# A change to a kernel

A Trainium2 kernel in raw Bass. Each change is traced through the code before it is run; then its result is given, and at the end why.

## The inputs

From the reference program:

~~~python
kernel_name = 'mk_adj_preln_d2_adj_r2_0a3ae3'
_drawn_inputs = setup_inputs
def setup_inputs(seed: int=0):
    np.random.seed(seed)
    _w = jnp.asarray
    def _rec_inputs():
        import jax
        import jax.numpy as jnp
        _gk = jax.random.key(seed)
        x = -9.806e-05 + 1 * jax.random.normal(jax.random.fold_in(_gk, 1), (4096, 64), jnp.float32)
        _a = jax.random.bernoulli(jax.random.fold_in(_gk, 2), 0.000976562, (4096, 4096))
        _a = jnp.logical_or(_a, jnp.swapaxes(_a, -1, -2))
        _a = jnp.logical_or(_a, jnp.eye(4096, dtype=bool))
        adj = _a.astype(jnp.int32)
        return (x, adj)
    x, adj = _rec_inputs()
    def _L0_gnn_setup():
        import jax, jax.numpy as jnp
        import numpy as np
        ALPHA = 0.2
        NEG_BIG = -9000000000000000.0
        key = jax.random.key(seed)
        k1, k2, k3, k4, k5 = jax.random.split(key, 5)
        N, M, F_in, F_out = (4096, 4096, 64, 64)
        item_embs = jax.random.normal(k1, (N, F_in), dtype=jnp.float32)
        entity_embs = jax.random.normal(k2, (M, F_in), dtype=jnp.float32)
        adj = jax.random.randint(k3, (N, M), 0, 2, dtype=jnp.int32)
        W = jax.random.normal(k4, (F_in, F_out), dtype=jnp.float32)
        a = jax.random.normal(k5, (2 * F_out, 1), dtype=jnp.float32)
        return {'item_embs': item_embs, 'entity_embs': entity_embs, 'adj': adj, 'W': W, 'a': a}
    _L0_gnn_all = _L0_gnn_setup()
    _L0_gnn_in = {k: v for k, v in _L0_gnn_all.items() if k in ('entity_embs', 'W', 'a')}
    del _L0_gnn_all
    def _L1_gnn_setup():
        import jax, jax.numpy as jnp
        import numpy as np
        N = 8192
        D = 64
        key = jax.random.key(seed)
        kx, ka = jax.random.split(key)
        x = jax.random.normal(kx, (N, D), dtype=jnp.float32)
        adj = jax.random.randint(ka, (N, N), 0, 2, dtype=jnp.int32)
        return {'x': x, 'adj': adj}
    _L1_gnn_all = _L1_gnn_setup()
    _L1_gnn_in = {k: v for k, v in _L1_gnn_all.items() if k in ()}
    del _L1_gnn_all
    return {'x': x, 'adj': adj, 'L0_gnn_entity_embs': _L0_gnn_in['entity_embs'], 'L0_gnn_W': _L0_gnn_in['W'], 'L0_gnn_a': _L0_gnn_in['a']}
def setup_inputs(seed=0):
    import zlib
    import numpy as np
    out = dict(_drawn_inputs(seed))
    spreads = {}
    factors = {}
    for name, (base, spread) in spreads.items():
        noise = np.random.default_rng([zlib.crc32(name.encode()), seed]).standard_normal(out[name].shape)
        drawn = base * np.exp(spread * noise) if base else spread * noise
        out[name] = jnp.asarray(drawn.astype(out[name].dtype))
    for name, factor in factors.items():
        out[name] = (out[name] * factor).astype(out[name].dtype)
    return out
~~~

## The kernel

This version passes the check below. Parts that the changes do not touch are left out, as marked.

~~~python
from contextlib import ExitStack
import concourse.bass as bass
from concourse import mybir
P = 128
F32 = mybir.dt.float32
BF16 = mybir.dt.bfloat16
FP8 = mybir.dt.float8e4
I32 = mybir.dt.int32
U16 = mybir.dt.uint16
U8 = mybir.dt.uint8
ALU = mybir.AluOpType
ACT = mybir.ActivationFunctionType
X = mybir.AxisListType.X
ALPHA = 0.2
EPS = 1e-5
HALF = 512
SUB = HALF // P
HALVES = (1, 1, 2, 2, 2)
CHUNK = 2048
RING = 22
YS = 4
LANDS = 3
TWO = 36
EARLY = 11
RATE = 1.6
LEAD = RING - 1
KC = 32
STEPS = 18
SHIFT = 13
BASE = 6
ROUND = 1.5 * 2.0 ** 23
FLOOR = 16.0
ORDER = ((0, 0), (0, 1), (1, 0), (1, 1), (2, 0), (2, 1), (3, 0), (3, 1), (0, 2), (0, 3), (1, 2), (1, 3),
         (2, 2), (2, 3), (3, 2), (3, 3), (0, 4), (0, 5), (1, 4), (1, 5), (2, 4), (2, 5), (3, 4), (3, 5),
         (0, 6), (0, 7), (1, 6), (1, 7), (2, 6), (2, 7), (3, 6), (3, 7))
PIECE_AT = (78, 82, 88, 92, 98, 102, 108, 112, 118, 122, 128, 132, 136, 140, 144, 148, 152, 156)
PIECES = len(PIECE_AT)
VISITS = (1, 3, 5, 7, 9)
OPENS = (0, 2, 4, 6, 8, 10, 12, 14, 16)
SHARED = 12
def graph_layers(nc, adj_t, xt, ent, w_t, a_cols, eye, out, edges_dram, part_dram, N, M, D):
    NB = len(HALVES)
    NH = N // HALF
    NP = NH // 2
    NT = M // P
    IT = N // P
    NQ = NT // 4
    first = [sum(HALVES[:b]) for b in range(NB + 1)]
    chunk0 = [f * NQ for f in first]
    NC = chunk0[NB]
    STEPS_ALL = NB * NT
    def width(b):
        return HALVES[b] * HALF
    def tiles(b):
        return 4 // HALVES[b]
    def block_of(q):
        return max(b for b in range(NB) if chunk0[b] <= q)
    def step_of(p):
        b = block_of(p)
        return b * NT + (p - chunk0[b]) * tiles(b)
    def step_past(p):
        return step_of(p) + tiles(block_of(p))
    def slot(q):
        return q % LANDS if q < TWO else q % 2
    def uses(q):
        return sum(slot(r) == slot(q) for r in range(q + 1))
    def before(q):
        return max([r for r in range(q) if slot(r) == slot(q)], default=None)
    def code_at(q):
        p = (q - EARLY) / RATE
        if p < 0:
            return -1
        if p >= chunk0[2]:
            p = q - LEAD
            return step_past(p) - 1
        return step_of(int(p)) + int((p - int(p)) * tiles(block_of(int(p))))
    def sum_at(b, k):
        n = code_at(chunk0[b] + (k + 1) * HALVES[b] - 1) + 2
        return max(n, read_at(b - 1) + 2) if b >= 2 else n
    def read_at(b):
        return sum_at(b, NQ - 1) + 1
    TURN = [read_at(b + 1) - b * NT + d for b, d in ((0, 2), (1, 2), (2, 1), (3, 1))]
    LARGEST = [t + 2 for t in TURN]
    SHIFTS = [t + 3 for t in TURN]
    VROWS = [SHIFTS[0] + 2, SHIFTS[1] + 1, SHIFTS[2] + 1, SHIFTS[3] + 1]
    SROWS = [(11,), (17, 21), (16, 18), (16, 18)]
    FIN = [dict(inv=1, bc=3, t=4, e=7, xc=10, sq=11, var=13, vs=14, h=17, hi=18, mid=21)]
    FIN += [dict(inv=0, bc=2, t=3, e=5, xc=7, sq=8, var=9, vs=10, h=12, hi=13, mid=14)] * (NB - 2)
    LONE_AT = 6
    ctx = ExitStack()
    with ctx:
        def sb(name, shape, dt):
            return ctx.enter_context(nc.sbuf_tensor(name, shape, dt))
        def ps(name, shape, dt=F32):
            return ctx.enter_context(nc.psum_tensor(name, shape, dt))
        def sem(name):
            return ctx.enter_context(nc.semaphore(name))
# ... lines 98 to 101 left out
        s8b = sb("s8b", [P, 2, 2 * HALF], F32)
        vx = sb("vx", [P, 2, 2 * HALF], BF16)
        gmax = sb("gmax", [P, 2 * HALF], F32)
        xs = sb("xs", [P, NP, HALF], F32)
        h0 = sb("h0", [P, NP, HALF], F32)
        enta = sb("enta", [P, NT, D + 1], F32)
        h3 = sb("h3", [P, IT, 3 * D], BF16)
        gtab = sb("gtab", [P, NT, KC], BF16)
        num = sb("num", [P, HALF], F32)
        ta = sb("ta", [P, HALF], F32)
        tm = sb("tm", [P, HALF], F32)
        rs = sb("rs", [P, HALF], F32)
        rows = sb("rows", [P, HALF], F32)
        mats = sb("mats", [P, 4, P], F32)
        eyeb = sb("eyeb", [P, P], BF16)
# ... lines 117 to 151 left out
        mean2 = mean.rearrange("p (s d) -> p s d", s=2)[:, :, 0]
        inv = rows[D:P]
        lone = rows[0:3].bitcast(BF16)
        prod = am[:, 16:20].rearrange("p c n -> p (c n)").bitcast(F32)[:, 0:NT * D].rearrange(
            "p (t d) -> p t d", d=D)
# ... lines 157 to 159 left out
        def ring_slot(v):
            return (v - 24 + chunk0[NB - 1]) % RING
        def edges(v):
            if v < SHARED:
                flat = land[:, 2, v % 2 * 1024:(v % 2 + 1) * 1024].bitcast(U8)
            elif v < 18:
                k = v - SHARED
                flat = land[:, k // 2, k % 2 * 1024:(k % 2 + 1) * 1024].bitcast(U8)
            else:
                flat = am[:, ring_slot(v)].bitcast(U8)
            return flat.rearrange("p (t i) -> p t i", t=4)
# ... lines 171 to 176 left out
        rowp = pa[:, 3]
        def acc(h):
            return pb[:, h % 3]
        def gather(v):
            p = ORDER[v][0]
            return pb[:, 3] if v <= VISITS[-1] else (pb[:, 2], pb[:, 3], pa[:, 0], pa[:, 1])[p]
        def bank_s(b, i):
            return (rowp, turned)[i]
        def bank_t(b, i):
            return (turned, rowp)[i]
# ... lines 187 to 196 left out
        consts = sem("consts")
        zeroed = sem("zeroed")
        eyeb_ready = sem("eyeb_ready")
        dve_chain = sem("dve_chain")
        pool_chain = sem("pool_chain")
# ... lines 202 to 226 left out
        srow_ps = sem("srow_ps")
        s8_ready = sem("s8_ready")
        coded = sem("coded")
        masked = sem("masked")
        g_done = sem("g_done")
        gmax_ready = sem("gmax_ready")
        gt_ps = sem("gt_ps")
        um_ready = sem("um_ready")
        vd_ready = sem("vd_ready")
        vrow_ps = sem("vrow_ps")
        vx_ready = sem("vx_ready")
        lone_ready = sem("lone_ready")
        am_ready = sem("am_ready")
        y_made = sem("y_made")
        exp_done = sem("exp_done")
        pv_done = sem("pv_done")
        num_sb = sem("num_sb")
        inv_sb = sem("inv_sb")
        inv_ps = sem("inv_ps")
        t_ready = sem("t_ready")
        neg_ready = sem("neg_ready")
        expm_ready = sem("expm_ready")
        c_ready = sem("c_ready")
        xc_ps = sem("xc_ps")
        sq_ready = sem("sq_ready")
        var_ps = sem("var_ps")
        relu_ready = sem("relu_ready")
        var_sb = sem("var_sb")
        rstd_ready = sem("rstd_ready")
        hh_ready = sem("hh_ready")
        hn_ps = sem("hn_ps")
        hi_ready = sem("hi_ready")
        rest_ready = sem("rest_ready")
        mid_ready = sem("mid_ready")
        h_ready = sem("h_ready")
# ... lines 262 to 264 left out
        def unit_of(j):
            return max(b for b in range(NB) if first[b] <= j) + 1
        def lanes(b):
            return slice(first[b] % 2 * D, first[b] % 2 * D + HALVES[b] * D)
        def pair(b):
            return first[b] // 2
        def halved(b):
            at = slice(first[b] * SUB, first[b + 1] * SUB)
            return rs[:, 0:HALVES[b] * SUB * D].rearrange("p (t d) -> p t d", d=D), at
        block = ctx.enter_context(nc.Block())
        @block.sync
        def _(sp):
            sp.dma_start(wt_sb[:], w_t).then_inc(ld_w, 16)
            sp.dma_start(a_sb[:], a_cols).then_inc(ld_w, 16)
            sp.dma_start(enta[:], ent).then_inc(ld_ent, 16)
            sp.dma_start(mats[:], eye).then_inc(ld_eye, 16)
            sp.dma_start(xs[:], xt).then_inc(ld_x, 16)
            def store(q):
                sp.wait_ge(coded, q + 1)
                sp.dma_start(edges_dram[:, q * CHUNK:(q + 1) * CHUNK], code[:, slot(q)]).then_inc(stored[slot(q)], 16)
            def load_edges(v):
                p, j = ORDER[v]
                if v < 2:
                    sp.wait_ge(coded, TWO)
                elif v < SHARED:
                    sp.wait_ge(piece_done, v - 1)
                elif v < 16:
                    sp.wait_ge(coded, NC)
                elif v < 18:
                    sp.wait_ge(piece_done, v - 5)
                elif v < 24:
                    sp.wait_ge(y_made, (NB - 1) * NT)
                else:
                    sp.wait_ge(y_made, step_past(48 + v - 24))
                if p == 0:
                    for h in range(2):
                        q = chunk0[h] + j
                        sp.wait_ge(stored[slot(q)], 16 * uses(q))
                        sp.dma_start(edges(v)[:, :, h * HALF:(h + 1) * HALF],
                                     edges_dram[:, q * CHUNK:(q + 1) * CHUNK].rearrange("p (t i) -> p t i", t=4)
                                     ).then_inc(edges_in[v], 16)
                else:
                    q = chunk0[p + 1] + 2 * j
                    for r in (q, q + 1):
                        sp.wait_ge(stored[slot(r)], 16 * uses(r))
                    sp.dma_start(edges(v), edges_dram[:, q * CHUNK:(q + 2) * CHUNK].rearrange("p (t i) -> p t i", t=4)
                                 ).then_inc(edges_in[v], 16)
            v = 0
            for q in range(NC):
                if q == TWO + 2:
                    store(TWO - 1)
                if before(q) is not None:
                    store(before(q))
                sp.dma_start(land[:, slot(q)], adj_t[q]).then_inc(landed[slot(q)], 16)
                while q >= TWO + 2 and v < SHARED and code_at(before(q)) >= PIECE_AT[v] - 9 and (
                        v < 2 or code_at(before(q)) >= PIECE_AT[v - 2] + 5):
                    load_edges(v)
                    v += 1
            for q in range(NC - 2, NC):
                store(q)
            for w in range(v, len(ORDER)):
                load_edges(w)
            sp.wait_ge(ev_stored, 16 * len(VISITS))
            sp.wait_ge(y_made, step_past(58))
            sp.dma_start(parts, part_dram).then_inc(parts_in, 16)
            for k in range(LANDS):
                sp.wait_ge(stored[k], 16 * sum(slot(q) == k for q in range(NC)))
        @block.gpsimd
        def _(pool):
            g = nc.gpsimd
            steps = [0]
            def link(ins):
                steps[0] += 1
                ins.then_inc(pool_chain, 1)
                pool.wait_ge(pool_chain, steps[0])
            g.iota(krow[:], [[1, KC]], base=0, channel_multiplier=0,
                   allow_small_or_imprecise_dtypes=True).then_inc(consts, 1)
            for k in range(P // KC):
                link(g.iota(wk[k * KC:(k + 1) * KC], [[0, 1]], base=1, channel_multiplier=1,
                            allow_small_or_imprecise_dtypes=True))
            g.tensor_scalar(wk[:], wk[:], float(STEPS), 0.0, ALU.mult, ALU.add).then_inc(consts, 1)
            g.memset(onesf[:], 1.0).then_inc(consts, 1)
            g.memset(onesb[:], 1.0).then_inc(consts, 1)
            g.memset(unit[:], 1.0).then_inc(consts, 1)
            g.memset(mhalf[:], -0.5).then_inc(consts, 1)
            g.memset(rows[:], 0.0).then_inc(zeroed, 1)
            g.memset(num[:], 0.0).then_inc(zeroed, 1)
            pool.wait_ge(consts, 6)
            pool.wait_ge(w1_sb, 1)
            g.tensor_tensor(w8[:], onesf[:], w1c[:].to_broadcast([P, P]), ALU.mult).then_inc(w8_ready, 1)
            pool.wait_ge(ld_eye, 16)
            link(g.tensor_tensor(w8s[:], w1c[:].to_broadcast([P, 2]), mean2, ALU.mult))
            g.tensor_scalar(w8s[:], w8s[:], float(D), 0.0, ALU.mult, ALU.add).then_inc(w8_ready, 1)
            def spread_out(p):
                pool.wait_ge(var0_sb, min(p, 1) + 1)
                link(g.tensor_scalar(rstd0[:, p], rstd0[:, p], 1.0, EPS, ALU.mult, ALU.add))
                link(g.tensor_tensor(rstd0[:, p], rstd0[:, p], mhalf[:], ALU.pow))
                g.tensor_tensor(yp[:, p].rearrange("p (t k) -> p t k", k=P),
                                eyef.unsqueeze(1).to_broadcast([P, 2 * SUB, P]),
                                rstd0[:, p].unsqueeze(2).to_broadcast([P, 2 * SUB, P]), ALU.mult).then_inc(sd_ready, 1)
            spread_out(0)
            pool.wait_ge(ld_ent, 16)
            w = NT // 2
            link(g.tensor_tensor(epart, enta[:, 0:w], enta[:, w:2 * w], ALU.add))
            while w > 2:
                w //= 2
                link(g.tensor_tensor(epart[:, 0:w], epart[:, 0:w], epart[:, w:2 * w], ALU.add))
            g.tensor_tensor(epart[:, 0], epart[:, 0], epart[:, 1], ALU.add).then_inc(epart_ready, 1)
            for p in range(1, NP):
                spread_out(p)
            pool.wait_ge(esum_sb, 1)
            def third(k, dst):
                return g.tensor_tensor(dst, esp[:, 0], eyef[:, k:k + 1].to_broadcast([P, D + 1]), ALU.mult)
            link(g.tensor_copy(esp[:, 0], esum[:, 0]))
            link(g.tensor_tensor(esum[:, 0], esum[:, 0], esp[:, 0], ALU.subtract))
            link(third(0, esp[:, 1]))
            link(g.tensor_copy(esp[:, 0], esum[:, 0]))
            link(g.tensor_tensor(esum[:, 0], esum[:, 0], esp[:, 0], ALU.subtract))
            link(third(1, esum[:, 1]))
            link(g.tensor_tensor(esp[:, 1], esp[:, 1], esum[:, 1], ALU.add))
            link(g.tensor_copy(esp[:, 0], esum[:, 0]))
            link(third(2, esum[:, 1]))
            g.tensor_tensor(esp[:, 1], esp[:, 1], esum[:, 1], ALU.add).then_inc(esp_ready, 1)
            def lone_rows(b):
                pool.wait_ge(vx_ready, first[b + 1])
                if b >= 1:
                    pool.wait_ge(pv_done, (b - 1) * NT + LONE_AT + 2)
                g.tensor_scalar(lone[:, 0:width(b)], vx[0:3, b % 2, 0:width(b)], -2.0 ** 126 * (1 - 2.0 ** -9), None,
                                ALU.is_le).then_inc(lone_ready, 1)
            def finish(b):
                p, r = pair(b), lanes(b)
                pool.wait_ge(t_ready, b + 1)
                link(g.tensor_tensor(ta[:], ta[:], h0[:, p], ALU.add))
                g.tensor_scalar(tm[:], ta[:], 0.0, None, ALU.min).then_inc(neg_ready, 1)
                link(g.tensor_scalar(ta[:], ta[:], 0.0, None, ALU.max))
                pool.wait_ge(expm_ready, b + 1)
                link(g.tensor_tensor(ta[:], ta[:], tm[:], ALU.add))
                g.tensor_tensor(xs[r, p], ta[r], xs[r, p], ALU.add).then_inc(c_ready, 1)
                pool.wait_ge(var_sb, b + 1)
                link(g.tensor_scalar(rstd[:], rstd[:], 1.0, EPS, ALU.mult, ALU.add))
                link(g.tensor_tensor(rstd[:], rstd[:], mhalf[:], ALU.pow))
                g.tensor_scalar(rstd[:], rstd[:], 0.5, 0.0, ALU.mult, ALU.add).then_inc(rstd_ready, 1)
                hh, at = halved(b)
                pool.wait_ge(hi_ready, b + 1)
                g.tensor_tensor(hh, hh, h3[:, at, 0:D], ALU.subtract).then_inc(rest_ready, 1)
                pool.wait_ge(mid_ready, b + 1)
                g.tensor_tensor(h3[:, at, 2 * D:3 * D], hh, h3[:, at, D:2 * D], ALU.subtract).then_inc(h_ready, 1)
            pool.wait_ge(zeroed, 2)
            lone_rows(0)
            for b in range(NB):
                if b + 1 < NB:
                    lone_rows(b + 1)
                finish(b)
        @block.scalar
        def _(act):
            sc = nc.scalar
            act.wait_ge(wrow_ps, 1)
            sc.copy(wrow[:], turned[:, 0:D]).then_inc(wrow_sb, 1)
            sc.activation(w1c[:], turned[:, D:D + 1], ACT.Copy, scale=1 - ALPHA).then_inc(w1_sb, 1)
            act.wait_ge(ld_eye, 16)
            sc.copy(eyeb[:], eyef).then_inc(eyeb_ready, 1)
            sc.activation(eye2[:], eyef, ACT.Copy, scale=2.0).then_inc(eyeb_ready, 1)
            def mask(q):
                act.wait_ge(coded, q + 1)
                if q == 15:
                    act.wait_ge(wrow_ps, 1)
                if q == 16:
                    act.wait_ge(tb_ready, 1)
                    act.wait_ge(esum_ps, 1)
                if q >= RING:
                    act.wait_ge(y_made, step_past(q - RING))
                sc.activation(am[:, q % RING], code[:, slot(q)], ACT.Sign).then_inc(masked, 1)
            def s_rows(b, h):
                i = h - first[b]
                act.wait_ge(srow_ps, h + 1)
                if b >= 2 and i == 0:
                    act.wait_ge(y_made, (b - 1) * NT)
                sc.copy(s8b[:, b % 2, i * HALF:(i + 1) * HALF], bank_s(b, i)).then_inc(s8_ready, 1)
            def v_rows(b, h):
                i = h - first[b]
                act.wait_ge(vrow_ps, h + 1)
                if b >= 2 and i == 0:
                    act.wait_ge(am_ready, chunk0[b - 1])
                    act.wait_ge(lone_ready, b - 1)
                sc.copy(vx[:, b % 2, i * HALF:(i + 1) * HALF], bank_s(b, i)).then_inc(vx_ready, 1)
            def numerator(h):
                b = max(b for b in range(NB) if first[b] <= h)
                act.wait_ge(pv_done, (b + 1) * NT)
                if b >= 1:
                    act.wait_ge(t_ready, b)
                else:
                    act.wait_ge(zeroed, 2)
                s = h % 2 * D
                sc.copy(num[s:s + D], acc(h)[0:D, :]).then_inc(num_sb, 1)
            def negatives(b):
                act.wait_ge(neg_ready, b + 1)
                sc.activation(tm[:], tm[:], ACT.Exp).then_inc(expm_ready, 1)
            def squares(b):
                act.wait_ge(xc_ps, b + 1)
                sc.activation(tm[:], turned, ACT.Square).then_inc(sq_ready, 1)
                sc.activation(ta[:], turned, ACT.Relu).then_inc(relu_ready, 1)
            def variances(b):
                act.wait_ge(var_ps, b + 1)
                if b >= 1:
                    act.wait_ge(hh_ready, b)
                sc.copy(rstd[:], rowp[:, 0:2 * SUB]).then_inc(var_sb, 1)
            def highs(b):
                hh, at = halved(b)
                act.wait_ge(hh_ready, b + 1)
                sc.copy(h3[:, at, 0:D], hh).then_inc(hi_ready, 1)
            def middles(b):
                hh, at = halved(b)
                act.wait_ge(rest_ready, b + 1)
                sc.copy(h3[:, at, D:2 * D], hh).then_inc(mid_ready, 1)
            def move_out(k):
                act.wait_ge(piece_done, VISITS[k] + 1)
                if k == 0:
                    act.wait_ge(stored[2], 16 * sum(slot(q) == 2 for q in range(NC)))
                else:
                    act.wait_ge(ev_stored, 16 * k)
                sc.copy(ev, pb[:, 3]).then_inc(ev_ready, 1)
                act.wait_ge(ev_ready, k + 1)
                act.dma_start(part_dram[:, k], ev).then_inc(ev_stored, 16)
            for p in range(NP):
                act.wait_ge(x0_ps, p + 1)
                sc.activation(yp[:, p, 0:HALF], pb[:, p], ACT.Square).then_inc(x0_sq, 1)
                sc.activation(h0[:, p], pb[:, p], ACT.Relu).then_inc(x0_relu, 1)
            def variances0(k, pairs):
                act.wait_ge(var0_ps, k)
                sc.copy(rstd0[:, pairs].rearrange("p u (s c) -> p u c s", s=2),
                        rowp[:, pairs.start * 2 * SUB:pairs.stop * 2 * SUB].rearrange("p (u c s) -> p u c s", c=SUB, s=2)
                        ).then_inc(var0_sb, 1)
# ... lines 497 to 502 left out
            act.wait_ge(esum_ps, 1)
            sc.copy(esum[:, 0], turned[:, 2 * D:3 * D + 1]).then_inc(esum_sb, 1)
            mask(NQ)
            v_rows(0, 0)
# ... lines 507 to 509 left out
            for n in range(STEPS_ALL):
                b, jt = n // NT, n % NT
                act.wait_ge(y_made, n + 1)
                y = yp[:, n % YS, 0:width(b)]
                sc.activation(y, y, ACT.Exp, bias=tbias[:, jt:jt + 1]).then_inc(exp_done, 1)
                if b >= 1:
                    f = FIN[b - 1]
                    for h in range(first[b - 1], first[b]):
                        if jt == f["inv"] + h - first[b - 1]:
                            numerator(h)
                    if jt == f["e"]:
# ... lines 521 to 538 left out
                for q in range(EARLY, NC):
                    if code_at(q) + 1 == n:
                        mask(q)
            for h in range(first[NB - 1], NH):
                numerator(h)
            negatives(NB - 1)
# ... lines 545 to 553 left out
        def _(dve):
            v = nc.vector
            steps = [0]
            def link(ins):
                steps[0] += 1
                ins.then_inc(dve_chain, 1)
                dve.wait_ge(dve_chain, steps[0])
            def codes(q):
                dve.wait_ge(landed[slot(q)], 16 * uses(q))
                if before(q) is not None:
                    dve.wait_ge(stored[slot(q)], 16 * (uses(q) - 1))
                    dve.wait_ge(masked, before(q) + 1)
                v.tensor_scalar(code[:, slot(q)], land[:, slot(q)], 2.0, 64.0, ALU.min, ALU.mult
                                ).then_inc(coded, 1)
            def normed(p):
                dve.wait_ge(rstd0_ps, p + 1)
                dve.wait_ge(x0_relu, p + 1)
                v.tensor_tensor(h0[:, p], h0[:, p], pb[:, p], ALU.mult).then_inc(h0_ready, 1)
# ... lines 572 to 576 left out
            link(v.tensor_reduce(tcol[:], prod, X, ALU.add))
            v.tensor_reduce(m2[:, 0:1], tcol[:], X, ALU.max)
            link(v.tensor_reduce(m2[:, 2:3], tcol[:], X, ALU.min))
            v.tensor_scalar(m2[:, 1:2], m2[:, 2:3], -1.0, None, ALU.mult).then_inc(m2_ready, 1)
            v.tensor_scalar(t8neg[:], tcol[:], ALPHA - 1.0, None, ALU.mult)
            codes(0)
            dve.wait_ge(m2t_ps, 1)
            link(v.tensor_reduce(r2[:], turned[0:2, 2 * P:3 * P], X, ALU.max))
            v.tensor_scalar(d2[:], eyef[0:2, 0:2], r2[:], None, ALU.mult).then_inc(d2_ready, 1)
            codes(1)
            dve.wait_ge(lim_ps, 1)
            link(v.tensor_copy(lim[:, 0:2], turned[:, 3 * P:3 * P + 2]))
            link(v.tensor_tensor(lim[:, 2:3], lim[:, 0:1], lim[:, 1:2], ALU.add))
            link(v.tensor_scalar(lim[:, 2:3], lim[:, 2:3], 1e-30, None, ALU.max))
            link(v.reciprocal(lim[:, 3:4], lim[:, 2:3]))
            link(v.tensor_scalar(lim[:, 4:5], lim[:, 3:4], KC - 1.0, None, ALU.mult))
            link(v.tensor_scalar(kq[:, 0], tcol[:], lim[:, 1:2], lim[:, 4:5], ALU.add, ALU.mult))
            link(v.tensor_scalar(kq[:, 1], kq[:, 0], ROUND, None, ALU.add))
            link(v.tensor_scalar(kq[:, 2], kq[:, 1], ROUND, None, ALU.subtract))
            link(v.tensor_tensor(kq[:, 3], kq[:, 0], kq[:, 2], ALU.subtract))
            link(v.tensor_scalar(kq[:, 1], kq[:, 3], 0.5, float(STEPS), ALU.add, ALU.mult))
            link(v.tensor_scalar(kq[:, 0], kq[:, 1], ROUND, None, ALU.add))
            link(v.tensor_scalar(kq[:, 1], kq[:, 0], ROUND, None, ALU.subtract))
            v.tensor_scalar(pw[:], kq[:, 1], SHIFT * 2.0 ** 23, BASE * 2.0 ** 23, ALU.mult, ALU.add)
            dve.wait_ge(consts, 6)
# ... lines 602 to 605 left out
            codes(2)
            link(v.tensor_scalar(lim[:, 5:6], lim[:, 2:3], 1.0 / ((KC - 1.0) * STEPS), None, ALU.mult))
            link(v.tensor_scalar(lim[:, 6:7], lim[:, 5:6], -1.5 * STEPS + 0.5 - BASE / SHIFT + 0.05, None, ALU.mult))
            link(v.tensor_tensor(lim[:, 7:8], lim[:, 6:7], lim[:, 1:2], ALU.subtract))
            link(v.tensor_scalar(lim[:, 8:9], lim[:, 7:8], -ALPHA, 0.0, ALU.mult, ALU.max))
            link(v.tensor_scalar(lim[:, 9:10], lim[:, 8:9], FLOOR, None, ALU.add))
            v.tensor_scalar(tbias[:], tcol[:], lim[:, 9:10], None, ALU.add).then_inc(tb_ready, 1)
            codes(3)
            for p in range(NP):
                normed(p)
                codes(4 + p)
            def read_sums(b):
                W = width(b)
                sums = pa[:, 0:HALVES[b]].rearrange("p k i -> p (k i)").bitcast(I32)
                dve.wait_ge(g_done, (b + 1) * NQ)
                if b >= 1:
                    dve.wait_ge(gt_ps, first[b])
                link(v.tensor_scalar(gmax[:, 0:W], sums, wk[:], None, ALU.min))
                v.scalar_tensor_tensor(out=gmax[:, 0:W], in0=sums, scalar=2.0 ** -23 / SHIFT, in1=gmax[:, 0:W],
                                       op0=ALU.mult, op1=ALU.add).then_inc(gmax_ready, 1)
            def largest(b, h):
                i = h - first[b]
                dve.wait_ge(gt_ps, h + 1)
                v.tensor_reduce(um[:, i * SUB:(i + 1) * SUB], bank_t(b, i).rearrange("p (c k) -> p c k", k=P),
                                X, ALU.max).then_inc(um_ready, 1)
            def shifts(b):
                s = HALVES[b] * SUB
                dve.wait_ge(um_ready, first[b + 1])
                dve.wait_ge(s_col, 1)
                v.tensor_scalar(vq[:, 3, 0:s], um[:, 0:s], STEPS / 2.0, -3e38, ALU.is_ge, ALU.mult)
                link(v.tensor_scalar(vq[:, 0, 0:s], um[:, 0:s], lim[:, 5:6], lim[:, 7:8], ALU.mult, ALU.add))
                link(v.tensor_tensor(vq[:, 1, 0:s], vq[:, 0, 0:s], s8c[:, first[b] * SUB:first[b + 1] * SUB], ALU.add))
                link(v.scalar_tensor_tensor(out=vq[:, 2, 0:s], in0=vq[:, 0, 0:s], scalar=ALPHA, in1=vq[:, 1, 0:s],
                                            op0=ALU.mult, op1=ALU.max))
                link(v.tensor_scalar(vb[:, 0, 0:s], vq[:, 2, 0:s], -1.0, lim[:, 9:10], ALU.mult, ALU.subtract))
                link(v.scalar_tensor_tensor(out=vb[:, 1, 0:s], in0=vq[:, 3, 0:s], scalar=-8.0, in1=vb[:, 0, 0:s],
                                            op0=ALU.add, op1=ALU.max))
                link(v.tensor_tensor(vb[:, 2, 0:s].bitcast(U16), vb[:, 1, 0:s].bitcast(U16),
                                     unit[:, 0:s].bitcast(U16), ALU.bitwise_xor))
                if b >= 1:
                    dve.wait_ge(vrow_ps, first[b])
                v.tensor_tensor(vd[:, 0:s], eyeb[:].unsqueeze(1).to_broadcast([P, s, P]),
                                vb[:, 2, 0:s].unsqueeze(2).to_broadcast([P, s, P]), ALU.mult).then_inc(vd_ready, 1)
            def put_shift(b, c):
                q = chunk0[b] + c
                if c == 0:
                    dve.wait_ge(vx_ready, first[b + 1])
                at = am[:, q % RING].bitcast(U16).rearrange("p (t i) -> p t i", t=tiles(b))
                v.tensor_tensor(at, at, vx[:, b % 2, 0:width(b)].bitcast(U16).unsqueeze(1).to_broadcast(
                    [P, tiles(b), width(b)]), ALU.bitwise_xor).then_inc(am_ready, 1)
            def inverse(h):
                b = max(b for b in range(NB) if first[b] <= h)
                dve.wait_ge(pv_done, (b + 1) * NT)
                if b >= 1:
                    dve.wait_ge(inv_ps, b)
                else:
                    dve.wait_ge(zeroed, 2)
                s = D + h % 2 * 32
                v.reciprocal(rows[s:s + 1], acc(h)[D:D + 1, :]).then_inc(inv_sb, 1)
            def weighted(b):
                dve.wait_ge(inv_ps, b + 1)
                dve.wait_ge(num_sb, first[b + 1])
                if b >= 1:
                    dve.wait_ge(hn_ps, b)
                v.tensor_tensor(ta[:], num[:], turned, ALU.mult).then_inc(t_ready, 1)
            def normed_again(b):
                m = HALVES[b]
                s = first[b] % 2
                dve.wait_ge(hn_ps, b + 1)
                dve.wait_ge(rstd_ready, b + 1)
                if b >= 1:
                    dve.wait_ge(h_ready, b)
                hh, at = halved(b)
                v.tensor_tensor(hh.rearrange("p (s c) d -> p c s d", s=m),
                                turned.rearrange("p (c s d) -> p c s d", c=SUB, d=D)[:, :, s:s + m],
                                rstd[:].rearrange("p (c s) -> p c s", s=2)[:, :, s:s + m].unsqueeze(3).to_broadcast(
                                    [P, SUB, m, D]), ALU.mult).then_inc(hh_ready, 1)
            codes(NQ)
            dve.wait_ge(s8c_ps, 1)
            v.tensor_copy(s8c[:].rearrange("p (u s c) -> p u c s", s=2, c=SUB),
                          pb[:, 3, 0:IT].rearrange("p (u c s) -> p u c s", s=2, c=SUB)).then_inc(s_col, 1)
            dve.wait_ge(eyeb_ready, 2)
            read_sums(0)
            codes(NQ + 1)
            largest(0, 0)
            shifts(0)
            codes(NQ + 2)
            put_shift(0, 0)
            for n in range(STEPS_ALL):
                b, jt = n // NT, n % NT
                W = width(b)
                T = tiles(b)
                c = jt // T
                if jt == 0:
                    dve.wait_ge(s8_ready, first[b + 1])
                if jt % T == 0:
                    dve.wait_ge(am_ready, chunk0[b] + c + 1)
                if n >= YS:
                    dve.wait_ge(pv_done, n - YS + 1)
                v.scalar_tensor_tensor(out=yp[:, n % YS, 0:W], in0=s8b[:, b % 2, 0:W], scalar=t8neg[:, jt:jt + 1],
                                       in1=am[:, (chunk0[b] + c) % RING, jt % T * W:(jt % T + 1) * W],
                                       op0=ALU.max, op1=ALU.add).then_inc(y_made, 1)
                if jt % T == T // 2 - 1 and c + 1 < HALVES[b] * NQ:
                    put_shift(b, c + 1)
                if b >= 1:
                    f = FIN[b - 1]
                    for h in range(first[b - 1], first[b]):
                        if jt == f["inv"] + h - first[b - 1]:
                            inverse(h)
                    if jt == f["t"]:
                        weighted(b - 1)
                    if jt == f["h"]:
                        normed_again(b - 1)
                for q in range(EARLY, NC):
                    if code_at(q) == n:
                        codes(q)
                if b + 1 < NB:
                    if n == read_at(b + 1):
                        read_sums(b + 1)
                    for h in range(first[b + 1], first[b + 2]):
                        if jt == LARGEST[b]:
                            largest(b + 1, h)
                    if jt == SHIFTS[b]:
                        shifts(b + 1)
                    if jt == NT - 1:
                        put_shift(b + 1, 0)
            for h in range(first[NB - 1], NH):
                inverse(h)
            weighted(NB - 1)
            def add_part(k):
                p = ORDER[VISITS[k]][0]
                return v.tensor_tensor(xs[:, p], xs[:, p], parts[:, k], ALU.add)
            dve.wait_ge(parts_in, 16)
            dve.wait_ge(xc_ps, NB - 1)
            link(add_part(0))
            link(add_part(1))
            link(add_part(2))
            link(add_part(4))
            normed_again(NB - 1)
            dve.wait_ge(c_ready, NB)
            dve.wait_ge(xc_ps, NB)
            link(add_part(3))
            for p in range(NP):
                dve.wait_ge(piece_done, 26 + 2 * p)
                v.scalar_tensor_tensor(out=yp[:, p, 0:HALF], in0=gather(24 + 2 * p), scalar=-1.0, in1=xs[:, p],
                                       op0=ALU.add, op1=ALU.add).then_inc(out_ready, 1)
        @block.tensor
        def _(pe):
# ... lines 754 to 768 left out
            def variance(p):
                pe.wait_ge(x0_sq, p + 1)
                if p == 1:
                    pe.wait_ge(var0_sb, 1)
                for c in range(SUB):
                    at = (p * SUB + c) * 2
                    mm = t.matmul(rowp[:, at:at + 2], yp[:, p, c * P:(c + 1) * P], mean2, start=True, stop=True)
                if p in (0, NP - 1):
                    mm.then_inc(var0_ps, 1)
            def deviation(p):
                pe.wait_ge(sd_ready, p + 1)
                pe.wait_ge(x0_relu, p + 1)
                for s in range(2):
                    mm = t.matmul(pb[s * D:(s + 1) * D, p], onesf[:, 0:D], yp[:, p, s * HALF:(s + 1) * HALF],
                                  start=True, stop=True, tile_position=(0, s * D))
                mm.then_inc(rstd0_ps, 1)
            def s_rows(b, h):
                i = h - first[b]
                pe.wait_ge(h0_ready, h // 2 + 1)
                pe.wait_ge(w8_ready, 2)
                if b >= 1:
                    pe.wait_ge(vx_ready, first[b])
                    pe.wait_ge(s8_ready, first[b])
                if b >= 2:
                    pe.wait_ge(hh_ready, b - 1)
                    pe.wait_ge(var_sb, b - 1)
                s = h % 2 * D
                t.matmul(bank_s(b, i), w8[s:s + D], h0[s:s + D, h // 2], start=True, stop=True).then_inc(srow_ps, 1)
            def biggest(b, k):
                m, T, W = HALVES[b], tiles(b), width(b)
                pe.wait_ge(masked, chunk0[b] + (k + 1) * m)
                if b >= 1 and k == 0:
# ... lines 801 to 809 left out
            def turn(b, h):
                i = h - first[b]
                pe.wait_ge(gmax_ready, b + 1)
                pe.wait_ge(s8_ready, first[b + 1])
                if b == 0:
                    pe.wait_ge(esum_sb, 1)
                if b >= 1:
                    pe.wait_ge(um_ready, first[b])
                for c in range(SUB):
                    mm = t.transpose(bank_t(b, i)[:, c * P:(c + 1) * P],
                                     gmax[:, i * HALF + c * P:i * HALF + (c + 1) * P], eyef)
                mm.then_inc(gt_ps, 1)
            def v_rows(b, h):
                i = h - first[b]
                pe.wait_ge(vd_ready, b + 1)
                pe.wait_ge(um_ready, first[b + 1])
                t.matmul(bank_s(b, i), onesb[:], vd[:, i * SUB:(i + 1) * SUB].rearrange("p c k -> p (c k)"),
                         start=True, stop=True).then_inc(vrow_ps, 1)
            def lone_rows(b, h):
                i = h - first[b]
                pe.wait_ge(esp_ready, 1)
                pe.wait_ge(lone_ready, b + 1)
                t.matmul(acc(h)[0:D + 1, :], esp[0:3, 1], lone[:, i * HALF:(i + 1) * HALF], start=False, stop=False)
            def spread(b):
                pe.wait_ge(inv_sb, first[b + 1])
                if b + 1 < NB:
                    pe.wait_ge(vx_ready, first[b + 2])
                else:
                    pe.wait_ge(hh_ready, b)
                t.matmul(turned, pick[D:P], inv, start=True, stop=True).then_inc(inv_ps, 1)
            def centred(b):
                pe.wait_ge(c_ready, b + 1)
                t.matmul(turned, centre, xs[:, pair(b)], start=True, stop=True).then_inc(xc_ps, 1)
            def variance_again(b):
                pe.wait_ge(sq_ready, b + 1)
                pe.wait_ge(relu_ready, b + 1)
                for c in range(SUB):
                    mm = t.matmul(rowp[:, 2 * c:2 * c + 2], tm[:, c * P:(c + 1) * P], mean2, start=True, stop=True)
                mm.then_inc(var_ps, 1)
                for c in range(SUB):
                    mm = t.transpose(turned[:, c * P:(c + 1) * P], ta[:, c * P:(c + 1) * P], eyef)
                mm.then_inc(hn_ps, 1)
            def neighbours(v, i):
                p, j = ORDER[v]
                jt = j * SUB + i
                if i == 0:
                    pe.wait_ge(edges_in[v], 32 if p == 0 else 16)
                    pe.wait_ge(h_ready, unit_of(j))
                    if v == 0:
                        pe.wait_ge(s_col, 1)
                    elif v - 1 in VISITS:
                        pe.wait_ge(ev_ready, VISITS.index(v - 1) + 1)
                    if v == 12:
                        pe.wait_ge(gmax_ready, NB)
                    if v == 16:
                        pe.wait_ge(num_sb, first[NB - 2] + 2)
                        pe.wait_ge(inv_sb, first[NB - 2] + 2)
                opens = v in OPENS
                closes = (v in VISITS or j == NH - 1) and i == SUB - 1
                for k in range(3):
                    for s in range(2):
                        mm = t.matmul(gather(v)[s * D:(s + 1) * D, :], h3[:, jt, k * D:(k + 1) * D],
                                      edges(v)[:, i, s * HALF:(s + 1) * HALF].bitcast(FP8),
                                      start=(opens and i == 0 and k == 0),
                                      stop=(closes and k == 2 and not (p == j // 2 and s == j % 2)),
                                      tile_position=(0, s * D))
                    if p == j // 2:
                        s = j % 2
                        mm = t.matmul(gather(v)[s * D:(s + 1) * D, i * P:(i + 1) * P], h3[:, jt, k * D:(k + 1) * D], eye2[:],
                                      start=False, stop=(closes and k == 2), tile_position=(0, s * D))
                if i == SUB - 1:
                    mm.then_inc(piece_done, 1)
            for p in range(NP):
                variance(p)
# ... lines 884 to 907 left out
            for n in range(STEPS_ALL):
# ... lines 909 to 918 left out
                        centred(b - 1)
                    if jt == f["var"]:
                        variance_again(b - 1)
                if b + 1 < NB:
                    for i, h in enumerate(range(first[b + 1], first[b + 2])):
                        if jt == SROWS[b][i]:
                            s_rows(b + 1, h)
                        if jt == TURN[b]:
                            turn(b + 1, h)
                        if jt == VROWS[b]:
                            v_rows(b + 1, h)
                pe.wait_ge(exp_done, n + 1)
                for h in range(first[b], first[b + 1]):
                    i = h - first[b]
                    if jt == 0:
                        if h >= 3:
                            pe.wait_ge(num_sb, h - 2)
                            pe.wait_ge(inv_sb, h - 2)
                    mm = t.matmul(acc(h)[0:D + 1, :], enta[:, jt], yp[:, n % YS, i * HALF:(i + 1) * HALF],
                                  start=(jt == 0), stop=(jt == NT - 1))
                mm.then_inc(pv_done, 1)
                if jt == LONE_AT:
                    for h in range(first[b], first[b + 1]):
                        lone_rows(b, h)
                for v, at in enumerate(PIECE_AT):
                    if at <= n < at + SUB:
                        neighbours(v, n - at)
            def pieces(tiles_of):
                for k in tiles_of:
                    neighbours(PIECES + k // SUB, k % SUB)
            pieces(range(0, 3))
            spread(NB - 1)
            pieces(range(3, 10))
            centred(NB - 1)
            pieces(range(10, 13))
            variance_again(NB - 1)
            pieces(range(13, (len(ORDER) - PIECES) * SUB))
def kernel(x, adj, L0_gnn_entity_embs, L0_gnn_W, L0_gnn_a):
# ... lines 957 to 959 left out
    N, D = x.shape
    M = adj.shape[1]
    NT, NP = M // P, N // HALF // 2
    parts = []
    r = 0
    for m in HALVES:
        t = 4 // m
        a = np.asarray(adj)[r:r + m * HALF].reshape(m * HALF, NT // t, t, P).transpose(1, 3, 2, 0)
# ... lines 968 to 971 left out
    side = np.arange(P) // D
    same = (side[:, None] == side[None, :]).astype(np.float32)
    pick = np.zeros((P, P), np.float32)
    pick[D, 0:D] = 1.0
# ... lines 976 to 986 left out
    ins = {k: nc.dram_tensor(k, v.shape, mybir.dt.from_np(v.dtype), kind="ExternalInput").ap()
           for k, v in arrays.items()}
    out = nc.dram_tensor("out", (NP, P, HALF), F32, kind="ExternalOutput").ap()
    edges_dram = nc.dram_tensor("edges_dram", (P, M * N // P), U8, kind="Internal").ap()
    part_dram = nc.dram_tensor("part_dram", (P, len(VISITS), HALF), F32, kind="Internal").ap()
# ... lines 992 to 996 left out
~~~

## The check

Each version is built for the chip and then run in the instruction-level simulator with its race detector on. The run must end, and the outputs must be finite and agree with the reference within bounds. A version can fail by a data race, a semaphore race, a deadlock, NaN or inf, wrong values, a read of memory that it has not written, or a refusal by the build. The simulator fills memory that was never written with NaN and refuses most reads of bytes that still belong to an earlier tile.

## Change 1, to the kernel above

~~~diff
--- before.py
+++ after.py
@@ -241,6 +241,7 @@
         exp_done = sem("exp_done")
         pv_done = sem("pv_done")
         num_sb = sem("num_sb")
+        den_sb = sem("den_sb")
         inv_sb = sem("inv_sb")
         inv_ps = sem("inv_ps")
         t_ready = sem("t_ready")
@@ -347,7 +348,8 @@
             g.memset(onesb[:], 1.0).then_inc(consts, 1)
             g.memset(unit[:], 1.0).then_inc(consts, 1)
             g.memset(mhalf[:], -0.5).then_inc(consts, 1)
-            g.memset(rows[:], 0.0).then_inc(zeroed, 1)
+            link(g.memset(rows[:], 0.0))
+            g.memset(rows[D + 32:D + 33], 1.0).then_inc(zeroed, 1)
             g.memset(num[:], 0.0).then_inc(zeroed, 1)
             pool.wait_ge(consts, 6)
             pool.wait_ge(w1_sb, 1)
@@ -385,12 +387,6 @@
             link(g.tensor_copy(esp[:, 0], esum[:, 0]))
             link(third(2, esum[:, 1]))
             g.tensor_tensor(esp[:, 1], esp[:, 1], esum[:, 1], ALU.add).then_inc(esp_ready, 1)
-            def lone_rows(b):
-                pool.wait_ge(vx_ready, first[b + 1])
-                if b >= 1:
-                    pool.wait_ge(pv_done, (b - 1) * NT + LONE_AT + 2)
-                g.tensor_scalar(lone[:, 0:width(b)], vx[0:3, b % 2, 0:width(b)], -2.0 ** 126 * (1 - 2.0 ** -9), None,
-                                ALU.is_le).then_inc(lone_ready, 1)
             def finish(b):
                 p, r = pair(b), lanes(b)
                 pool.wait_ge(t_ready, b + 1)
@@ -409,11 +405,7 @@
                 g.tensor_tensor(hh, hh, h3[:, at, 0:D], ALU.subtract).then_inc(rest_ready, 1)
                 pool.wait_ge(mid_ready, b + 1)
                 g.tensor_tensor(h3[:, at, 2 * D:3 * D], hh, h3[:, at, D:2 * D], ALU.subtract).then_inc(h_ready, 1)
-            pool.wait_ge(zeroed, 2)
-            lone_rows(0)
             for b in range(NB):
-                if b + 1 < NB:
-                    lone_rows(b + 1)
                 finish(b)
         @block.scalar
         def _(act):
@@ -454,8 +446,11 @@
                     act.wait_ge(t_ready, b)
                 else:
                     act.wait_ge(zeroed, 2)
-                s = h % 2 * D
-                sc.copy(num[s:s + D], acc(h)[0:D, :]).then_inc(num_sb, 1)
+                s = h % 2
+                if b >= 1:
+                    act.wait_ge(inv_ps, b)
+                sc.copy(rows[D + s * 32:D + s * 32 + 1], acc(h)[D:D + 1, :]).then_inc(den_sb, 1)
+                sc.copy(num[s * D:(s + 1) * D], acc(h)[0:D, :]).then_inc(num_sb, 1)
             def negatives(b):
                 act.wait_ge(neg_ready, b + 1)
                 sc.activation(tm[:], tm[:], ACT.Exp).then_inc(expm_ready, 1)
@@ -653,15 +648,21 @@
                 at = am[:, q % RING].bitcast(U16).rearrange("p (t i) -> p t i", t=tiles(b))
                 v.tensor_tensor(at, at, vx[:, b % 2, 0:width(b)].bitcast(U16).unsqueeze(1).to_broadcast(
                     [P, tiles(b), width(b)]), ALU.bitwise_xor).then_inc(am_ready, 1)
-            def inverse(h):
-                b = max(b for b in range(NB) if first[b] <= h)
-                dve.wait_ge(pv_done, (b + 1) * NT)
-                if b >= 1:
-                    dve.wait_ge(inv_ps, b)
+            def lone_rows(b):
+                dve.wait_ge(vx_ready, first[b + 1])
+                if b >= 1:
+                    dve.wait_ge(pv_done, (b - 1) * NT + LONE_AT + 2)
                 else:
                     dve.wait_ge(zeroed, 2)
-                s = D + h % 2 * 32
-                v.reciprocal(rows[s:s + 1], acc(h)[D:D + 1, :]).then_inc(inv_sb, 1)
+                v.tensor_scalar(lone[:, 0:width(b)], vx[0:3, b % 2, 0:width(b)], -2.0 ** 126 * (1 - 2.0 ** -9), None,
+                                ALU.is_le).then_inc(lone_ready, 1)
+            def inverses(b):
+                dve.wait_ge(den_sb, first[b + 1])
+                turn32 = gmax[D:P, 0:HALF]
+                cols = turn32.rearrange("p (c k) -> p c k", k=32)[:, :, 0:1]
+                link(v.transpose(turn32, inv))
+                link(v.reciprocal(cols, cols))
+                v.transpose(inv, turn32).then_inc(inv_sb, 1)
             def weighted(b):
                 dve.wait_ge(inv_ps, b + 1)
                 dve.wait_ge(num_sb, first[b + 1])
@@ -691,6 +692,7 @@
             shifts(0)
             codes(NQ + 2)
             put_shift(0, 0)
+            lone_rows(0)
             for n in range(STEPS_ALL):
                 b, jt = n // NT, n % NT
                 W = width(b)
@@ -709,9 +711,8 @@
                     put_shift(b, c + 1)
                 if b >= 1:
                     f = FIN[b - 1]
-                    for h in range(first[b - 1], first[b]):
-                        if jt == f["inv"] + h - first[b - 1]:
-                            inverse(h)
+                    if jt == f["inv"] + HALVES[b - 1]:
+                        inverses(b - 1)
                     if jt == f["t"]:
                         weighted(b - 1)
                     if jt == f["h"]:
@@ -728,9 +729,9 @@
                     if jt == SHIFTS[b]:
                         shifts(b + 1)
                     if jt == NT - 1:
+                        lone_rows(b + 1)
                         put_shift(b + 1, 0)
-            for h in range(first[NB - 1], NH):
-                inverse(h)
+            inverses(NB - 1)
             weighted(NB - 1)
             def add_part(k):
                 p = ORDER[VISITS[k]][0]
@@ -831,7 +832,7 @@
                 pe.wait_ge(lone_ready, b + 1)
                 t.matmul(acc(h)[0:D + 1, :], esp[0:3, 1], lone[:, i * HALF:(i + 1) * HALF], start=False, stop=False)
             def spread(b):
-                pe.wait_ge(inv_sb, first[b + 1])
+                pe.wait_ge(inv_sb, b + 1)
                 if b + 1 < NB:
                     pe.wait_ge(vx_ready, first[b + 2])
                 else:
@@ -863,7 +864,6 @@
                         pe.wait_ge(gmax_ready, NB)
                     if v == 16:
                         pe.wait_ge(num_sb, first[NB - 2] + 2)
-                        pe.wait_ge(inv_sb, first[NB - 2] + 2)
                 opens = v in OPENS
                 closes = (v in VISITS or j == NH - 1) and i == SUB - 1
                 for k in range(3):
@@ -933,7 +933,6 @@
                     if jt == 0:
                         if h >= 3:
                             pe.wait_ge(num_sb, h - 2)
-                            pe.wait_ge(inv_sb, h - 2)
                     mm = t.matmul(acc(h)[0:D + 1, :], enta[:, jt], yp[:, n % YS, i * HALF:(i + 1) * HALF],
                                   start=(jt == 0), stop=(jt == NT - 1))
                 mm.then_inc(pv_done, 1)
~~~

### Trace

1. Hunks in order.
- New semaphore `den_sb`.
- GpSimd: the `rows` memset is linked, a new memset puts 1.0 in partition 96, and `zeroed` moves to it.
- GpSimd `lone_rows`, its calls and `pool.wait_ge(zeroed, 2)` go.
- ScalarE `numerator`: a new copy of `acc(h)[D:D + 1]` into `rows` partition 64 or 96, a wait on `inv_ps`, an increment of `den_sb`.
- VectorE: `inverse(h)` is replaced by `inverses(b)`, which transposes `inv` into `gmax[D:P, 0:HALF]`, takes reciprocals and transposes back. `lone_rows` moves here.
- `lone_rows(0)` before the loop, `inverses(b - 1)` at `jt == f["inv"] + HALVES[b - 1]`, `lone_rows(b + 1)` at `jt == NT - 1`, tail `inverses(NB - 1)`.
- TensorE: `spread` waits `inv_sb >= b + 1`. Two `inv_sb` waits go.

2. Numbers. NT = 32, NQ = 8, first = [0,1,2,4,6,8], chunk0 = [0,8,16,32,48,64]. `inverses` runs at jt 2 of b=1, jt 1 of b=2 and jt 2 of b=3 and 4, so n = 34, 65, 98, 130, then the tail.

3. What does `inverses` compute? VectorE transposes 32×32 blocks (the Trainium skill, "VectorE: DVE Perf Modes"). Partition 64 of `rows`, columns 32c..32c+31, lands in column 32c of partitions 64..95, and partition 96 likewise in 96..127. `cols` selects column 32c, 16 per partition. The back transpose returns the reciprocals to partitions 64 and 96, and zeros stay elsewhere. Block 0 writes only partition 64, and partition 96 holds 1.0, whose reciprocal is 1. Block 1 (h=1) writes partition 96. Partition 64 holds 1/den of block 0 and becomes den again, finite. Its lanes 0..63 are outside `lanes(1)` = 64..127, so no infinity and no effect on `xs[r, p]`. Both dims are multiples of 32, fp32, SBUF to SBUF, start partition 64: legal.

4. `rows` writers and readers. Block 0's copy follows `zeroed >= 2`, which needs both the partition-96 memset and the `num` memset. `inverses(0)` follows `den_sb >= 1`, so it inherits that. For b ≥ 1 the copy waits `inv_ps >= b`, so `spread(b - 1)` has read `inv`, and that followed `inv_sb >= b`. `den_sb` reaches first[b+1] = 1, 2, 4, 6, 8 from one engine. For two halves, `inverses` waits for both. `lone` lies in partitions 0..2, apart from `inv`. Closed.

5. Dropped `inv_sb` waits. VectorE no longer reads `acc`. Both reads are on ScalarE, whose queue is strict FIFO (the Trainium skill, "PSUM — Partial Sum Buffer"), and `num_sb` rides on the second copy. `pe.wait_ge(num_sb, h - 2)` therefore follows the denominator copy. ScalarE is now the only reader of `acc`, so no new collision.

6. New user of `gmax`: who else touches partitions 64..127, columns 0..511? `read_sums(b)` writes `gmax[:, 0:W]` on VectorE, and `turn` reads it on TensorE at `jt == TURN[b]`. Timing of `read_at`:
- read_at(1): code_at(15): p = 2.5, step_of(2) = 8, plus 2 = 10; sum_at 12; read_at 13. TURN[0] = 15.
- read_at(2): code_at(31): p = 12.5, step 32+16+2 = 50; 52; 53. TURN[1] = 23, n = 55.
- read_at(3): code_at(47): p = 22.5, 64+12+1 = 77; 79; 80. TURN[2] = 17, n = 81.
- read_at(4): code_at(63): p = 32.5 ≥ 16. This branch also applies to q = 47, since 22.5 ≥ chunk0[2] = 16, so the line above is wrong.

7. Correction. q = 47: p = 26, step_of = 64 + 10·2 = 84, step_past 86, code_at 85; sum_at 87; read_at(3) = 88; TURN[2] = 25, n = 89, LARGEST 27, SHIFTS 28, VROWS 29. q = 63: p = 42, block 3, 96+20 = 116, past 118, code_at 117; read_at(4) = 120; TURN[3] = 25, n = 121. All are below 32, which agrees with the loop.

8. Does `inverses` overwrite `gmax` while `turn` reads it? `largest(b + 1, h)` waits `gt_ps >= h + 1` on VectorE at n = 17, 57, 91, 123, each before the next `inverses` at 34, 65, 98, 130. For b = 0, `largest(0, 0)` precedes the loop. The write after TensorE's read is ordered by `dve.wait_ge(gt_ps, h + 1)`. No `inverses` falls between a `read_sums` and its `turn` (13–15, 53–55, 88–89, 120–121).

9. Same engine on `gmax`. Is the first transpose ordered after the last `read_sums` write? That write increments `gmax_ready`, `turn` waits on it, and VectorE waits `gt_ps`. Is the next `read_sums` write ordered after the back transpose's read? The transpose increments `inv_sb`, `spread` waits and increments `inv_ps`, and `weighted(b - 1)` waits `inv_ps >= b` at jt 4 or 3, before n = 53, 88, 120. Successive `inverses` are ordered the same way. Inside, two links order the reads after writes. The declarations at lines 98–101, 117–151 and 157–159 are left out, and so is part of `biggest`; no printed line aliases `gmax`.

10. `lone_rows` on VectorE. At b = 0, n = 31, `lone_rows(1)` waits `vx_ready >= 2` (needed by `put_shift(1, 0)` at the same place) and `pv_done >= 8`. The matmul that reads `lone` for block 0 issues after step 6 with no increment. Matmuls complete in program order (the Trainium skill, "TensorE: Matmul & The Clock Gate"), and count 8 comes from step 7, after it. For block 4 at n = 127 the wait is 104. `lone_ready` counts 1..5, and TensorE's wait at jt 6 is met. ScalarE's `lone_ready >= b - 1` guards `vx` and refers to a long-past call. `vx` is only read by the neighbour `put_shift`. bf16 widths up to 1024 fit 512 fp32 columns. GpSimd's dropped `zeroed` wait protected only `lone`, and VectorE now holds it for b = 0.

11. Cycles? b = 1: VectorE at jt 2 has made y for n = 34 and waits `den_sb >= 1`. ScalarE does `numerator(0)` after the exp of jt 1, needing `pv_done >= 32`, which is available. b = 2: `numerator(1)` at jt 0 needs `pv_done >= 64`, `t_ready >= 1`, `inv_ps >= 1`, all from block 1's time. VectorE waits at jt 1. b = 3: numerators at jt 0 and 1, `inverses` at jt 2 after y of n = 98, and `spread` at bc = 2. The `spread` call is in left-out lines; the printed `centred` and `variance_again` precede the step's matmul. TensorE at jt 2 has finished jt 1. VectorE's wait at n = 98 is `pv_done >= 95`. TensorE at jt 0 waits `num_sb >= h - 2`: for h = 6, 7 that is 4, 5, and 5 comes from `numerator(4)` at jt 0, needing `pv_done >= 128` only. For h = 4, 5 it is 2, 3, the same pattern. Tail: `numerator(6)` needs `inv_ps >= 4`, given at jt 2 of block 4. No cycle.

12. `inv_sb` now counts 1..5, and `spread(b)` is the only printed waiter, at b + 1. A leftover waiter with old counts in left-out lines cannot be checked.

13. Weighing. No printed line yields a race, a cycle or a bad value. The riskiest new access is the transpose into `gmax`, closed by `dve.wait_ge(gt_ps, h + 1)` in `largest` and by `dve.wait_ge(inv_ps, b + 1)` in `weighted`. Next is the denominator copy, covered for the reuse of its bank through `num_sb` on the following instruction. A pass is expected.

Verdict before the run: it passes the check (chance of passing: 77 in 100).

### Result

The version failed with a data race.

~~~text
RaceCondition: Serialization hazard (Pool instruction with Q7 core 0 writing SBUF partitions 96-111 then Pool instruction with Q7 core 6 writing SBUF partitions 96-111): the earlier instruction is Pool instruction #17 and engine Pool is only synchronized with Pool instructions through #16 when the current instruction issues; two Q7 cores both reading, or both writing, the same 16 SBUF partitions at the same time can corrupt data and hang the Pool engine (seen on trn2 hardware). Make the Pool engine wait for the earlier instruction's completion before it issues the current one.
Earlier instruction:
I-409 :  PL Memset wait:S[pool_chain]>=5 out=[dt.float32@rows_set+49152:[[512, 1], [1, 512]]] mode=Const constant=1065353216  update:S[zeroed]++1
Current instruction:
I-410 :  PL Memset out=[dt.float32@num_set:[[512, 128], [1, 512]]] mode=Const constant=0  update:S[zeroed]++1
~~~

## Trying a fix

Pool instruction #17, I-409, is the new `g.memset(rows[D + 32:D + 33], 1.0)`. Its operand starts at partition 96, so its core 0 serves 96-111. The following I-410, `g.memset(num[:], 0.0)`, starts at partition 0, so there core 6 serves 96-111. Both write, and no wait separates them: I-409's `pool_chain` >= 5 comes from linking the `rows` memset and synchronizes only through #16. The added one-partition memset set this off. Pool must wait for #17 before I-410 issues. A wait on `zeroed` >= 1 directly behind this memset is the place. The only other printed Pool operands off partition 0 are the `wk` iotas, which are linked, and `xs[r, p]`, followed by the `var_sb` wait.

~~~diff
--- before.py
+++ after.py
@@ -351,4 +351,5 @@
             link(g.memset(rows[:], 0.0))
             g.memset(rows[D + 32:D + 33], 1.0).then_inc(zeroed, 1)
+            pool.wait_ge(zeroed, 1)
             g.memset(num[:], 0.0).then_inc(zeroed, 1)
             pool.wait_ge(consts, 6)
~~~

At the new wait only the partition-96 memset can have raised `zeroed`, and the `num` increment comes after it, so the count is exact and other waiters still see 2. Every later Pool instruction is also ordered behind #17. The remaining risk is a fault hidden behind this early stop: the 64-partition transposes through `gmax`, the in-place reciprocal, or a left-out `inv_sb` waiter. The printed waits cover these, so a pass is likelier than not. Chance of passing: 81 in 100.

The patched version passed the check.

The check passed, so the added wait removes the reported hazard; the patched version was not run on a chip. The patch cures the fault and gives up only the overlap of the one-partition memset with the `num` memset. In the forecast, "The printed waits cover these" is false of the "left-out `inv_sb` waiter" it lists: a printed wait cannot settle an unprinted one. That item was a guess, and the run met no such fault. The list of printed Pool operands off partition 0 also misses `ta[r]`, which is read by the instruction that writes `xs[r, p]`; the same `var_sb` wait follows it.

## Why change 1 failed

The rule comes from the message: two Q7 cores both reading or both writing the same 16 partitions need a completion wait, even across different tensors. The Trainium skill, "GPSIMD Engine Reference", says consecutive Pool instructions are no barrier between cores. In the passing kernel both memsets, of `rows` and of `num`, spanned 128 partitions, so each group of partitions kept one core. The message reports corruption and hangs on trn2 hardware; no chip run is shown.

The trace in hindsight. No step compared the added memset with its GpSimd neighbour. Step 1 recorded "a new memset puts 1.0 in partition 96, and `zeroed` moves to it". Step 4 checked only the consumers on other engines ("needs both the partition-96 memset and the `num` memset") and ended "Closed." It compared the accesses to `rows` alone and did not ask whether two Pool writes to different tensors can conflict. Step 13's "No printed line yields a race, a cycle or a bad value" is therefore false. The partition-sliced `g.iota(wk[k * KC:(k + 1) * KC], ...)` calls, each wrapped in `link`, were a printed hint.

Step 11 holds a slip in "needing `pv_done >= 128` only". `numerator(4)` belongs to block 3, so its wait of (3 + 1) × 32 = 128 is right, but it also waits `t_ready >= 3` and `inv_ps >= 3`, which the finish of block 2 gives during block 3. It follows ScalarE's exp of n = 128, for which TensorE has already waited; no cycle results. Step 6's value for q = 47 was corrected in step 7.

To carry over. When a change adds a GpSimd instruction with an operand that starts at another partition than those of the GpSimd instructions around it, check the instructions before and after it, as far as a wait by GpSimd on the earlier one's completion separates them from it. If two different cores would both read, or both write, the same 16-partition group, even in different tensors, look for a wait by GpSimd itself on the earlier one's completion.
